# A change to a kernel

A Trainium2 kernel in raw Bass. Each change is traced through the code before it is run; then its result is given, and at the end why.

## The inputs

The reference program's inputs, by name, type and shape:

~~~text
x: float32 [8, 100, 256]
ctx_512: float32 [8, 1444, 64]
L0_xattn_Wq: float32 [256, 256]
L0_xattn_Wkv_expand: float32 [512, 64]
L0_xattn_Wout: float32 [256, 256]
L0_ffn_router_w: float32 [8, 256]
L0_ffn_gate_up_proj: float32 [8, 256, 1024]
L0_ffn_down_proj: float32 [8, 512, 256]
L0_ffn_shared_gate_w: float32 [256, 512]
L0_ffn_shared_up_w: float32 [256, 512]
L0_ffn_shared_down_w: float32 [512, 256]
L1_xattn_Wq: float32 [2048, 256]
L1_xattn_w_kc_q: float32 [16, 128, 192]
L1_xattn_w_kc_kv: float32 [16, 128, 64]
L1_xattn_W_qr: float32 [16, 192, 64]
L1_xattn_W_kr: float32 [16, 64, 64]
L1_xattn_Wo: float32 [256, 2048]
L1_ffn_w_gate: float32 [1024, 256]
L1_ffn_w_up: float32 [1024, 256]
L1_ffn_w_down: float32 [256, 1024]
L1_ffn_ln_weight: float32 [1024]
~~~

## The kernel

This version passes the check below. Parts that the changes do not touch are left out, as marked.

~~~python
from contextlib import ExitStack
import concourse.bass as bass
from concourse import mybir
F32 = mybir.dt.float32
F32R = mybir.dt.float32r
BF16 = mybir.dt.bfloat16
ALU = mybir.AluOpType
ACT = mybir.ActivationFunctionType
AX = mybir.AxisListType
B, S, D = 8, 100, 256
T = B * S
HT = T // 2
DC = D // 128
LC, CD = 1444, 64
NH, HD = 16, 16
HS = 32
HG = 4
NG = NH // HG
NE, FI = 8, 512
FM = FI // 128
QK, QB, RD = 128, 192, 64
KT = 12
KP = -(-LC // KT)
KL = LC - (KP - 1) * KT
GH = NH // 2
GQ = GH * S
MT = -(-NH * S // 128)
MN = 482
MSTART = (0, 481, 962)
F1 = 1024
FC = F1 // 128
SLOTS = NG * KT
LAG = 3
KEEP_AT, TURN_AT, SPREAD_AT = 3, 4, 5
X_SLOT = 0
KEY_SLOT = (7, 9, 11)
BIG_SLOT = (1, 4, 7, 10)
LAT_SLOT = (4, 7, 10, 12)
M_SLOT = (14, 18, 22, 24, 26, 28, 30, 32, 34, 36, 37, 39, 40)
MX_SLOT = 42
OUT_SLOT = 8
XQ_SLOT, GU_SLOT = 17, (19, 21)
SQ_SLOT, QH_SLOT = 22, (25, 27, 29, 31)
HQ_SLOT, DOWN_SLOT = 35, 38
X4_SLOT, H_NORM_SLOT = 12, 24
ROTATE_SLOT = (4, 5, 7, 8, 10, 11)
LN_EPS, RMS_EPS, Q_EPS, Q_MAX = 1e-5, 1e-6, 1e-5, 127.0
ROUND = 12582912.0
MASKED = -1e30
ITEMS = (NE + 1) * FM * 2
EBUF = 3
PT_BUF, PS_BUF = 3, 4
KV_BUF = 3
def key_rows(t):
    return KP if t < KL else KP - 1
def key_start(t):
    return t * KP if t <= KL else KL * KP + (t - KL) * (KP - 1)
def m_rows(i):
    return min(128, NH * S - 128 * i)
def max_bank(b, i):
    return 0 if b == 0 and i % 2 else 4
def build(nc, x, ctx_in, wq0, wkv0, wout0, router, gate_up, down, sh_gate, sh_up, sh_down,
          wq1, kcq, kckv, wqr, wkr, wo1, fg, fu, fd, lnw, rope_q, rope_kc, rope_ks, out):
    with ExitStack() as ctx:
        def sem(name):
            return ctx.enter_context(nc.semaphore(name))
        total = 212544
        slab_at = -(-nc.sbuf_base // 64) * 64
        ctx.enter_context(nc.sbuf_tensor("slab", [128, total // 4 + 16], F32))
        cursor = [0]
        def size_of(shape, dt):
            n = 2 if dt == BF16 else 4
            for d in shape[1:]:
                n *= d
            return -(-n // 32) * 32
        def place(name, shape, dt=F32):
            at = cursor[0]
            cursor[0] += size_of(shape, dt)
            assert cursor[0] <= total, (name, cursor[0])
            return nc.alloc_sbuf_tensor_at(name, shape, dt, offset=slab_at + at)
# ... lines 81 to 124 left out
        wo_n = place("wo_n", [128, DC, NH * QK])
        woT = [place(f"woT{i}", [QK, 2, D]) for i in range(2)]
        end_1 = cursor[0]
        cursor[0] = after_fixed
        wq1_n = place("wq1_n", [QK, NH, D])
        kcq_n = place("kcq_n", [QK, NH, QB])
        fw = place("fw", [128, 2 * F1])
        fq = [place(f"fq{i}", [128, 2 * F1], BF16) for i in range(3)]
        end_2 = cursor[0]
        cursor[0] = after_fixed
        kv = [place(f"kv{i}", [KP, KT, 2 * CD + 1], F32R) for i in range(KV_BUF)]
        craw = [place(f"craw{i}", [KP, KT, CD]) for i in range(2)]
        ropekc = place("ropekc", [KP, KT, CD])
        ropeks = place("ropeks", [KP, KT, CD])
        kcos = place("kcos", [KP, 2, CD])
        ksin = place("ksin", [KP, 2, CD])
        kraw = place("kraw", [KP, 2, CD])
        ctu = place("ctu", [128, GQ])
        ct = place("ct", [128, GQ])
        lnw_b = place("lnw_b", [S, F1])
        sums = [place(f"sums{i}", [CD + 1, HT]) for i in range(2)]
        y = [place(f"y{i}", [S, D]) for i in range(2)]
        end_3 = cursor[0]
        after_stage = max(end_1, end_2, end_3)
        cursor[0] = after_stage
        xnT = place("xnT", [128, DC, T])
        xn = place("xn", [S, B, D])
        wqT = place("wqT", [128, DC, NG, 128])
# ... lines 153 to 165 left out
        cursor[0] = turned_once
# ... lines 167 to 171 left out
        cursor[0] = turned_once
        oT = place("oT", [128, DC, S])
        ao = place("ao", [S, D])
        cursor[0] = after_stage + size_of([128, DC, T], F32)
# ... lines 176 to 182 left out
        cursor[0] = after_stage + 3 * size_of([128, DC, T], F32)
        yT = place("yT", [128, DC, T])
        cursor[0] = after_stage
# ... lines 186 to 205 left out
        ps = ctx.enter_context(nc.psum_tensor("ps", [128, 8, 512], F32))
# ... lines 207 to 211 left out
        tails_set = sem("tails_set")
        ld_rk, ld_lnw = sem("ld_rk"), sem("ld_lnw")
# ... lines 214 to 220 left out
        qb_product, qb_kept_a, qb_kept_v = sem("qb_product"), sem("qb_kept_a"), sem("qb_kept_v")
# ... lines 222 to 233 left out
            sem("sc_turned"), sem("sc_kept"), sem("sc_spread"), sem("sc_spread_kept"))
        xr_ready, gu_done, silu_done, h_ready, down_done = (
            sem("xr_ready"), sem("gu_done"), sem("silu_done"), sem("h_ready"), sem("down_done"))
        y_kept_a, y_kept_v, y_turned, x2_ready = sem("y_kept_a"), sem("y_kept_v"), sem("y_turned"), sem("x2_ready")
        var3_ready, rstd3_ready, xn3_ready, x3_turned, x3_kept = (
            sem("var3_ready"), sem("rstd3_ready"), sem("xn3_ready"), sem("x3_turned"), sem("x3_kept"))
        craw_clear, kv_ready, k_turned, k_kept = (
            sem("craw_clear"), sem("kv_ready"), sem("k_turned"), sem("k_kept"))
        qbig_done, rope_done, q_done, q_hi, q_lo = (
            sem("qbig_done"), sem("rope_done"), sem("q_done"), sem("q_hi"), sem("q_lo"))
        m_done, m_reduced, m_turned, m_kept = sem("m_done"), sem("m_reduced"), sem("m_turned"), sem("m_kept")
        max_row = [sem(f"max_row{i}") for i in range(2)]
        s_done, ph_ready, pl_ready, pv_done = (
            sem("s_done"), sem("ph_ready"), sem("pl_ready"), sem("pv_done"))
# ... lines 248 to 257 left out
        SET_UP = 7 + NE
        ST1 = 16
        block = ctx.enter_context(nc.Block())
        def load_expert(sp, e):
            g, d, s = egu[e % EBUF], edn[e % EBUF], ld_e[e % EBUF]
            if e == 0:
                sp.dma_start(g[:, :, 0:FI], sh_gate.rearrange("(c p) n -> p c n", p=128)).then_inc(s, 16)
                sp.dma_start(g[:, :, FI:2 * FI], sh_up.rearrange("(c p) n -> p c n", p=128)).then_inc(s, 16)
                sp.dma_start(d[:, :, :], sh_down.rearrange("(m p) n -> p m n", p=128)).then_inc(s, 16)
            else:
                sp.dma_start(g[:, :, :], gate_up[e - 1].rearrange("(c p) n -> p c n", p=128)).then_inc(s, 16)
                sp.dma_start(d[:, :, :], down[e - 1].rearrange("(m p) n -> p m n", p=128)).then_inc(s, 16)
        def load_ternary(sp, i):
            if i:
                sp.wait_ge(w_scaled, i)
            dst = fw[:, :].rearrange("p (r n) -> p r n", r=2 if i == 2 else FC)
            sp.dma_start(dst, (fg, fu, fd)[i].rearrange("(r p) n -> p r n", p=128)).then_inc(ld_f[i], 16)
        def expert_loaded(e):
            return 32 * (e // EBUF + 1) + (16 if e % EBUF == 0 else 0)
        def load_keys(sp, b):
            if b >= 2:
                sp.wait_ge(kv_ready, KT // 2 * (b - 1))
            c = craw[b % 2]
            sp.dma_start(c[0:KP - 1, :, :], ctx_in[b, 0:(KP - 1) * KT, :].rearrange("(p t) d -> p t d", t=KT)).then_inc(ld_craw[b % 2], 16)
            sp.dma_start(c[KP - 1:KP, 0:KL, :], ctx_in[b, (KP - 1) * KT:LC, :].rearrange("(p t) d -> p t d", t=KL)).then_inc(ld_craw[b % 2], 16)
        def store_y(sp, b):
            sp.wait_ge(y_ready, b + 1)
            sp.dma_start(out[b], y[b % 2][:, :]).then_inc(y_stored[b % 2], 16)
        @block.sync
        def _(sp):
# ... lines 288 to 303 left out
            sp.wait_ge(out0_done, B)
            sp.wait_ge(o0_kept, B)
            sp.wait_ge(x1_ready, B)
            sp.wait_ge(xn2_turned, B)
            for e in range(EBUF):
                load_expert(sp, e)
            load_ternary(sp, 1)
            for e in range(EBUF, NE + 1):
                sp.wait_ge(down_done, 2 * FM * (e - EBUF + 1))
                load_expert(sp, e)
                if e == 5:
                    load_ternary(sp, 2)
            sp.wait_ge(qb_product, NH)
            sp.wait_ge(fq_turned, 6)
            sp.dma_start(ropekc[0:KP - 1, :, :], rope_kc[0:(KP - 1) * KT, :].rearrange("(p t) d -> p t d", t=KT)).then_inc(ld_rk, 16)
            sp.dma_start(ropeks[0:KP - 1, :, :], rope_ks[0:(KP - 1) * KT, :].rearrange("(p t) d -> p t d", t=KT)).then_inc(ld_rk, 16)
            sp.dma_start(lnw_b[:, :], lnw.rearrange("(a n) -> a n", a=1).to_broadcast([S, F1])).then_inc(ld_lnw, 16)
            sp.wait_ge(craw_clear, 2)
            sp.dma_start(ropekc[KP - 1:KP, 0:KL, :], rope_kc[(KP - 1) * KT:LC, :].rearrange("(p t) d -> p t d", t=KL)).then_inc(ld_rk, 16)
            sp.dma_start(ropeks[KP - 1:KP, 0:KL, :], rope_ks[(KP - 1) * KT:LC, :].rearrange("(p t) d -> p t d", t=KL)).then_inc(ld_rk, 16)
            load_keys(sp, 0)
            load_keys(sp, 1)
            for b in range(B):
                sp.wait_ge(m_kept, b + 1)
                if b >= 2:
                    sp.wait_ge(s_done, SLOTS * (b - 1))
                row = ql[b % 2][CD:CD + 1, :].bitcast(F32)
                for i0, n in ((0, MT - 1), (MT - 1, 1)):
                    w = m_rows(i0)
                    sp.dma_start(row[:, 128 * i0:128 * i0 + n * w].rearrange("a (i q) -> a i q", q=w),
# ... lines 334 to 340 left out
            for i in range(2):
                sp.wait_ge(y_stored[i], 16 * B // 2)
        def rotate_keys(pool, step, b, j):
            c, k = craw[b % 2], kv[b % KV_BUF]
            h = CD // 2
            r, t = slice(0, key_rows(2 * j)), slice(2 * j, 2 * j + 2)
            if j == 0:
                pool.wait_ge(ld_craw[b % 2], 32 * (b // 2 + 1))
                if b >= KV_BUF:
                    pool.wait_ge(pv_done, SLOTS * (b - KV_BUF + 1))
            nc.gpsimd.tensor_tensor(kcos[r, :, :], c[r, t, :], ropekc[r, t, :], ALU.mult)
            nc.gpsimd.tensor_tensor(ksin[r, :, 0:h], c[r, t, h:CD], ropeks[r, t, 0:h], ALU.mult)
            step(nc.gpsimd.tensor_tensor(ksin[r, :, h:CD], c[r, t, 0:h], ropeks[r, t, h:CD], ALU.mult))
            step(nc.gpsimd.tensor_tensor(kraw[r, :, :], kcos[r, :, :], ksin[r, :, :], ALU.add))
            step(nc.gpsimd.tensor_copy(k[r, t, CD:2 * CD], kraw[r, :, :]))
            nc.gpsimd.tensor_tensor(k[r, t, 0:CD], kraw[r, :, :], k[r, t, CD:2 * CD].bitcast(F32), ALU.subtract)\
                .then_inc(kv_ready, 1)
            pool.wait_ge(kv_ready, KT // 2 * b + j + 1)
        def norm_x4(pool, power, b):
            pool.wait_ge(var4_ready, b + 1)
            power(rstd4[:, :], veps4[:, :], S).then_inc(rstd4_ready, 1)
        def norm_h(pool, power, b):
            pool.wait_ge(varh_ready, b + 1)
            power(rstdh[:, :], vh[:, :], S).then_inc(rstdh_ready, 1)
        @block.gpsimd
        def _(pool):
            steps = [0]
            def step(ins):
                steps[0] += 1
                ins.then_inc(pool_step, 1)
                pool.wait_ge(pool_step, steps[0])
            def power(dst, src, rows):
                return nc.gpsimd.tensor_tensor(dst, src, mhalf[0:rows, 0:src.shape[1]], ALU.pow)
            step(nc.gpsimd.memset(ident[:, :], 0.0))
            step(nc.gpsimd.affine_select(out=ident[:, :], in_=ident[:, :], compare_op=ALU.not_equal, fill=1.0,
                                         base=0, pattern=[[-1, 128]], channel_multiplier=1))
            nc.gpsimd.tensor_copy(ident_bf[:, :], ident[:, :]).then_inc(set_up, 1)
            nc.gpsimd.memset(mhalf[:, :], -0.5).then_inc(set_up, 1)
            nc.gpsimd.memset(ones[:, :], 1.0).then_inc(set_up, 1)
            nc.gpsimd.memset(wqT[:, :, :, :], 0.0).then_inc(set_up, 1)
            nc.gpsimd.memset(wkT[:, :, :], 0.0).then_inc(set_up, 1)
            nc.gpsimd.memset(vaug[:, :, :, HD:HD + 1], 1.0).then_inc(set_up, 1)
            for e in range(NE):
                nc.gpsimd.memset(order[:, e:e + 1], float(NE - e)).then_inc(set_up, 1)
            step(nc.gpsimd.memset(mask[:, :], 0.0))
            nc.gpsimd.affine_select(out=mask[:, :], in_=mask[:, :], compare_op=ALU.is_ge, fill=MASKED,
# ... lines 387 to 390 left out
            for i in range(B + 2):
                if i < B:
                    pool.wait_ge(s0_max, i + 1)
                    nc.gpsimd.tensor_tensor(sm[i % 2][:, :, :], sm[i % 2][:, :, :],
                                            mx0[i % 2][:, :].unsqueeze(2).to_broadcast([S, NH, S]),
                                            ALU.subtract).then_inc(s0_shifted, 1)
                if i >= 2:
                    b = i - 2
                    pool.wait_ge(var2_ready, b + 1)
                    power(rstd[:, b:b + 1], veps[:, b:b + 1], S).then_inc(rstd2_ready, 1)
            for i in range(3):
                pool.wait_ge(w_abs, i + 1)
                nc.gpsimd.partition_all_reduce(wsum[:, i:i + 1], wcol[:, i:i + 1], 128,
                                               bass.bass_isa.ReduceOp.add).then_inc(w_mean, 1)
                pool.wait_ge(w_quant, 2 * i + 1)
                step(nc.gpsimd.tensor_scalar(fw[:, :], fw[:, :], winv[:, i:i + 1], 1.0, ALU.mult, ALU.min))
                step(nc.gpsimd.tensor_scalar(fw[:, :], fw[:, :], -1.0, ROUND, ALU.max, ALU.add))
                nc.gpsimd.tensor_scalar(fq[i][:, :], fw[:, :], ROUND, None, ALU.subtract).then_inc(w_scaled, 1)
                pool.wait_ge(w_scaled, i + 1)
                pool.wait_ge(w_quant, 2 * i + 2)
            pool.wait_ge(var3_ready, 1)
            power(rstd[:, :], veps[:, :], S).then_inc(rstd3_ready, 1)
            pool.wait_ge(qb_product, NH)
            pool.wait_ge(fq_turned, 6)
            pool.wait_ge(ld_rk, 32)
            for i in range(KV_BUF):
                step(nc.gpsimd.memset(kv[i][:, :, 2 * CD:2 * CD + 1].bitcast(F32), 1.0))
            for i in range(2):
                nc.gpsimd.memset(craw[i][:, :, :], 0.0).then_inc(craw_clear, 1)
                step(nc.gpsimd.memset(nmx[i][:, :], 0.0))
                nc.gpsimd.memset(kh1[i][CD:CD + 1, :].bitcast(F32), 1.0).then_inc(tails_set, 1)
                pool.wait_ge(tails_set, i + 1)
            pool.wait_ge(ld_rk, 64)
            for b in range(2):
                for j in range(KT // 2):
                    rotate_keys(pool, step, b, j)
            for b in range(B):
                for s in range(SLOTS):
                    k = SLOTS * b + s
                    pool.wait_ge(ph_ready, k + 1)
                    if k >= PS_BUF:
                        pool.wait_ge(pv_done, k - PS_BUF + 1)
                    r = slice(0, key_rows(k % KT))
                    nc.gpsimd.tensor_tensor(pl[k % PS_BUF][r, :], pt[k % PT_BUF][r, :], ph[k % PS_BUF][r, :].bitcast(F32),
                                            ALU.subtract).then_inc(pl_ready, 1)
                    if b and s == X4_SLOT:
# ... lines 437 to 447 left out
        def _(pe):
            mm, turn = nc.tensor.matmul, nc.tensor.transpose
            def job_bank(n):
                if n >= 4:
                    pe.wait_ge(w_kept, n - 3)
                return ps[:, 4 + n % 4, :]
# ... lines 454 to 487 left out
            def proj_bank():
                if job >= 4:
                    pe.wait_ge(proj_kept_v if job % 2 else proj_kept_a, (job - 4) // 2 + 1)
                return ps[:, job % 4, :]
            for n in range(2):
# ... lines 493 to 512 left out
            def stage_turn(i):
                pe.wait_ge(st_kept, i + 1 if i < 2 else i - 1 + 2)
                o = ps[:, 4 + i % 2, :]
                if i < 8:
# ... lines 517 to 550 left out
            for step in range(B + 3):
# ... lines 552 to 582 left out
                if 2 <= step <= B + 1:
                    b = step - 2
                    pe.wait_ge(ao_ready, b + 1)
                    if b:
                        pe.wait_ge(xn2_kept, b - 1) if b > 1 else None
                        pe.wait_ge(x1_ready, b)
                    for c in range(DC):
# ... lines 590 to 595 left out
                if step >= 3:
                    b = step - 3
                    pe.wait_ge(xn2_ready, b + 1)
                    pe.wait_ge(x1_ready, min(b + 2, B))
                    for c in range(DC):
                        last = turn(ps[:, 7, S * c:S * c + S], xn[:, b, 128 * c:128 * c + 128], ident[0:S, 0:S])
# ... lines 602 to 611 left out
            for h in range(NH):
                if h >= 4:
                    pe.wait_ge(qb_kept_v if h % 2 else qb_kept_a, (h - 4) // 2 + 1)
                for c in range(DC):
                    last = mm(ps[:, h % 4, QB * c:QB * c + QB], wq1_n[:, h, 128 * c:128 * c + 128], kcq_n[:, h, :],
                              start=True, stop=True)
                last.then_inc(qb_product, 1)
            pe.wait_ge(score_ready, 1)
            for b in range(B):
# ... lines 621 to 658 left out
            for b in range(B):
                if b >= 4:
                    pe.wait_ge(x2_ready, b - 3)
                for c in range(DC):
                    last = turn(ps[0:S, 4 + b % 4, 128 * c:128 * c + 128], yT[:, c, S * b:S * b + S], ident[:, :])
# ... lines 664 to 679 left out
            def turn_x3(b):
                pe.wait_ge(xn3_ready, b + 1)
                for c in range(DC):
                    last = turn(ps[:, 4, S * c:S * c + S], xn3[:, 128 * c:128 * c + 128], ident[0:S, 0:S])
                last.then_inc(x3_turned, 1)
            def q_big(b, g):
                if g == 0:
                    pe.wait_ge(x3_kept, b + 1)
                if NG * b + g:
                    pe.wait_ge(rope_done, NG * b + g)
                for i in range(HG):
                    h = HG * g + i
                    for c in range(DC):
                        mm(ps[:, 4, S * i:S * i + S], wqb[:, c, h, 0:128], x3T[:, c, :], start=c == 0, stop=c == DC - 1)
                for i in range(HG // 2):
                    h = HG * g + 2 * i
                    for c in range(DC):
                        last = mm(ps[:, 5, S * i:S * i + S], wqt[:, c, h:h + 2, :].rearrange("p h q -> p (h q)"),
                                  x3T[:, c, :], start=c == 0, stop=c == DC - 1)
                last.then_inc(qbig_done, 1)
            def q_latent(b, g):
                k = NG * b + g
                pe.wait_ge(rope_done, k + 1)
                if k:
                    pe.wait_ge(q_lo, k)
                if g == 2 and b >= 2:
                    pe.wait_ge(x3_ready, b - 1)
                for i in range(HG):
                    h = HG * g + i
                    for j in range(3):
                        last = mm(ps[0:CD, 6, S * i:S * i + S], amat[:, h, j, :],
                                  xyz[k % 2][:, j, i, :], start=j == 0, stop=j == 2)
                last.then_inc(q_done, 1)
            def turn_keys(b, j):
                pe.wait_ge(kv_ready, KT // 2 * b + 2 * j + 2)
                if 3 * b + j:
                    pe.wait_ge(k_kept, 3 * b + j)
                if j == 0 and b >= 2:
                    pe.wait_ge(c_ready, NG * (b - 1))
                for t in range(4 * j, 4 * j + 4):
                    at = key_start(t) - key_start(4 * j)
                    last = turn(ps[:, 7, at:at + key_rows(t)], kv[b % KV_BUF][0:key_rows(t), t, 0:2 * CD].bitcast(F32),
                                ident[0:key_rows(t), 0:key_rows(t)])
                last.then_inc(k_turned, 1)
            def max_tile(b, i):
                k = MT * b + i
                if i == 0:
                    pe.wait_ge(q_lo, NG * (b + 1))
                    pe.wait_ge(k_kept, 3 * (b + 1))
                behind = 2 if b == 0 and i else 1
                if k >= behind:
                    pe.wait_ge(m_reduced, k - behind + 1)
                w = m_rows(i)
                for n in range(3):
                    last = mm(ps[0:w, max_bank(b, i) + n, 0:MN], qh[b % 2][:, 128 * i:128 * i + w],
                              khl[b % 2][:, MSTART[n]:MSTART[n] + MN], start=True, stop=True)
                last.then_inc(m_done, 1)
            def turn_max(b):
                pe.wait_ge(tails_set, 2)
                pe.wait_ge(m_reduced, MT * (b + 1))
                turn(ps[0:MT, 6, 0:128], nmx[b % 2][:, :], ident[:, :]).then_inc(m_turned, 1)
            def scores(k):
                b, c, t = k // SLOTS, k // KT % NG, k % KT
                if k % SLOTS == 0:
                    pe.wait_ge(max_row[b % 2], 32 * (b // 2 + 1))
                if k >= 2:
                    pe.wait_ge(ph_ready, k - 1)
                keys = slice(key_start(t), key_start(t) + key_rows(t))
                for lhs, rhs, first in ((khl[b % 2], qh[b % 2], True), (kh1[b % 2], ql[b % 2], False)):
                    last = mm(ps[0:key_rows(t), k % 2, 0:HT], lhs[:, keys], rhs[:, HT * c:HT * c + HT],
                              start=first, stop=not first)
                last.then_inc(s_done, 1)
            def values(k):
                b, t, q = k // SLOTS, k % KT, k // KT
                pe.wait_ge(ph_ready, k + 1)
                if t == 0 and q >= 2:
                    pe.wait_ge(c_kept, q - 1)
                r, bank = slice(0, key_rows(t)), ps[:, 2 + q % 2, 0:HT]
                w, hi, lo = kv[b % KV_BUF], ph[k % PS_BUF], pl[k % PS_BUF]
                mm(bank[0:CD + 1, :], w[r, t, CD:2 * CD + 1], hi[r, :], start=t == 0, stop=False)
                mm(bank[0:CD, :], w[r, t, 0:CD], hi[r, :], start=False, stop=False)
                pe.wait_ge(pl_ready, k + 1)
                mm(bank[0:CD + 1, :], w[r, t, CD:2 * CD + 1], lo[r, :], start=False, stop=t == KT - 1).then_inc(pv_done, 1)
            def turn_sums(q):
                pe.wait_ge(sums_kept, q + 1)
                if q:
                    pe.wait_ge(c_ready, q)
                if q % NG == 0 and q // NG + 1 < B:
                    pe.wait_ge(k_kept, 3 * (q // NG + 2))
                for i in range(HG):
                    last = mm(ps[0:S, 7, i:i + 1], sums[q % 2][CD:CD + 1, S * i:S * i + S], ones[CD:CD + 1, 0:1],
                              start=True, stop=True)
                last.then_inc(sums_turned, 1)
            def spread_sums(q):
                a = q % NG // 2
                pe.wait_ge(sums_inverted, q + 1)
                for i in range(HG):
                    last = mm(ps[CD * a:CD * a + CD, 7, S * i:S * i + S], inv[q % 2][:, i:i + 1].to_broadcast([S, CD]),
                              ident[0:S, 0:S], start=True, stop=True)
                last.then_inc(sum_spread, 1)
            def attention_out(b):
                pe.wait_ge(c_ready, NG * (b + 1))
                if b + 2 < B:
                    pe.wait_ge(q_lo, NG * (b + 2) + 2)
                for h in range(GH):
                    last = mm(ps[0:S, 6, 0:D], ct[:, S * h:S * h + S], bmat[:, h, :], start=h == 0, stop=h == GH - 1)
                last.then_inc(o_done, 1)
            def maxima_read(b, s):
                if b + 2 < B:
                    pe.wait_ge(m_reduced, MT * (b + 2) + sum(x < s for x in M_SLOT))
            def turn_xq(b):
                pe.wait_ge(xq_ready, b + 1)
                maxima_read(b, XQ_SLOT)
                o = ps[:, 4, :].bitcast(BF16)
                for c in range(DC):
                    last = turn(o[:, S * c:S * c + S], xq[:, 128 * c:128 * c + 128], ident_bf[0:S, 0:S])
                last.then_inc(xq_turned, 1)
# ... lines 797 to 812 left out
            def turn_hq(b):
                pe.wait_ge(hq_ready, b + 1)
                maxima_read(b, HQ_SLOT)
                o = ps[:, 4, :].bitcast(BF16)
                for f in range(FC):
                    last = turn(o[:, S * f:S * f + S], hq[:, 128 * f:128 * f + 128], ident_bf[0:S, 0:S])
                last.then_inc(hq_turned, 1)
            def ffn_down(b):
                pe.wait_ge(hq_kept, b + 1)
                maxima_read(b, DOWN_SLOT)
                for f in range(FC):
                    last = mm(ps[0:S, 5, 0:D], hqT[:, f, :], wdT[:, f, :], start=f == 0, stop=f == FC - 1)
                last.then_inc(down1_done, 1)
            def feed_forward_read(b, s):
                if s > XQ_SLOT:
                    pe.wait_ge(xq_kept, b + 1)
                if s > GU_SLOT[1]:
                    pe.wait_ge(h1_part, 2 * b + 2)
                if s > HQ_SLOT:
                    pe.wait_ge(hq_kept, b + 1)
                if s > DOWN_SLOT:
                    pe.wait_ge(y_ready, b + 1)
            turn_x3(0)
            q_big(0, 0)
            turn_keys(0, 0)
            for g in range(1, NG):
                q_big(0, g)
                q_latent(0, g - 1)
                if g < 3:
                    turn_keys(0, g)
            q_latent(0, NG - 1)
            pe.wait_ge(tails_set, 2)
            for i in range(MT):
                max_tile(0, i)
            turn_max(0)
            for b in range(B):
                pe.wait_ge(m_kept, b + 1)
                if b >= 2:
                    pe.wait_ge(y_ready, b - 1)
                for s in range(SLOTS):
# ... lines 853 to 899 left out
        def _(act):
            def keep(dst, src, **more):
                return nc.scalar.activation(dst, src, ACT.Copy, **more)
            act.wait_ge(set_up, SET_UP)
# ... lines 904 to 970 left out
            for h in range(0, NH, 2):
                act.wait_ge(qb_product, h + 1)
                o = ps[:, h % 4, 0:DC * QB].rearrange("p (c q) -> p c q", c=DC)
                keep(wqb[:, :, h, :], o[:, :, 0:128])
# ... lines 975 to 996 left out
            def keep_x3(b):
                act.wait_ge(x3_turned, b + 1)
                keep(x3T[:, :, :].rearrange("p c q -> p (c q)"), ps[:, 4, 0:DC * S]).then_inc(x3_kept, 1)
            def keep_q(b, g):
                k = NG * b + g
                act.wait_ge(q_done, k + 1)
                if g == 0 and b >= 2:
                    act.wait_ge(s_done, SLOTS * (b - 1))
                for p in (0, CD):
                    last = nc.scalar.activation(qh[b % 2][p:p + CD, HT * g:HT * g + HT], ps[0:CD, 6, 0:HT], ACT.Copy)
                last.then_inc(q_hi, 1)
            def keep_keys(b, j):
                act.wait_ge(k_turned, 3 * b + j + 1)
                if j == 0 and b >= 2:
                    act.wait_ge(s_done, SLOTS * (b - 1))
                k0 = key_start(4 * j)
                n = key_start(4 * j + 4) - k0
                keep(khl[b % 2][:, k0:k0 + n], ps[:, 7, 0:n])
                keep(kh1[b % 2][0:CD, k0:k0 + n], ps[CD:128, 7, 0:n]).then_inc(k_kept, 1)
            def keep_max(b):
                act.wait_ge(m_turned, b + 1)
                if b >= 2:
                    act.wait_ge(max_row[b % 2], 32 * (b // 2))
                nc.scalar.activation(nmr[b % 2][:, :], ps[0:MT, 6, 0:128], ACT.Copy).then_inc(m_kept, 1)
            def keep_context(q):
                act.wait_ge(pv_done, KT * (q + 1))
                if q >= 2:
                    act.wait_ge(sums_turned, q - 1)
                if q >= NG:
                    act.wait_ge(c_ready, q - NG + 1)
                keep(sums[q % 2][CD:CD + 1, :], ps[CD:CD + 1, 2 + q % 2, 0:HT]).then_inc(sums_kept, 1)
                a = q % NG // 2
                keep(ctu[CD * a:CD * a + CD, HT * (q % 2):HT * (q % 2) + HT], ps[0:CD, 2 + q % 2, 0:HT]).then_inc(c_kept, 1)
            def keep_xq(b):
                act.wait_ge(xq_turned, b + 1)
                o = ps[:, 4, :].bitcast(BF16)
                keep(xqT[:, :, :].rearrange("p c q -> p (c q)"), o[:, 0:DC * S]).then_inc(xq_kept, 1)
            def silu_gate(b):
                act.wait_ge(g_done, b + 1)
                if b:
                    act.wait_ge(hq_ready, b)
                nc.scalar.activation(sg1[:, :].rearrange("p (n q) -> p n q", n=2), ps[0:S, 5:7, :], ACT.Silu,
                                     scale=qsc[:, 2:3]).then_inc(silu1_done, 1)
            def square_h(b):
                act.wait_ge(h1_part, 2 * b + 2)
                nc.scalar.activation(sg1[:, :], h1[:, :], ACT.Square, accum_out=ssq[:, 0:1]).then_inc(h1_square, 1)
            def turn_hq(b):
                act.wait_ge(hq_turned, b + 1)
                o = ps[:, 4, :].bitcast(BF16)
                keep(hqT[:, :, :].rearrange("p f q -> p (f q)"), o[:, 0:FC * S]).then_inc(hq_kept, 1)
            keep_x3(0)
            keep_keys(0, 0)
            for g in range(1, NG):
                keep_q(0, g - 1)
                if g < 3:
                    keep_keys(0, g)
            keep_q(0, NG - 1)
            keep_max(0)
            for b in range(B):
                for s in range(SLOTS):
                    k = SLOTS * b + s
                    act.wait_ge(s_done, k + 1)
                    if k >= PT_BUF:
# ... lines 1060 to 1091 left out
        def _(dve):
            steps = [0]
            tt, ts, stt = nc.vector.tensor_tensor, nc.vector.tensor_scalar, nc.vector.scalar_tensor_tensor
            def step(ins):
                steps[0] += 1
                ins.then_inc(dve_step, 1)
                dve.wait_ge(dve_step, steps[0])
# ... lines 1099 to 1163 left out
            def over(v):
                return v.unsqueeze(2).to_broadcast([S, B, NE])
# ... lines 1166 to 1173 left out
            for h in range(1, NH, 2):
                dve.wait_ge(qb_product, h + 1)
                o = ps[:, h % 4, 0:DC * QB].rearrange("p (c q) -> p c q", c=DC)
                nc.vector.tensor_copy(wqb[:, :, h, :], o[:, :, 0:128])
# ... lines 1178 to 1180 left out
            def scaled_x(e):
                dve.wait_ge(sc_spread_kept, e)
                if e >= 3:
                    dve.wait_ge(gu_done, 2 * FM * (e - 1))
                tt(xr[e % 2][:, :, :], xnT[:, :, :], scB[:, e - 1, :].unsqueeze(1).to_broadcast([128, DC, T]),
                   ALU.mult).then_inc(xr_ready, 1)
            def weight_mean(i):
                dve.wait_ge(ld_f[i], 16)
                nc.vector.tensor_reduce(wcol[:, i:i + 1], fw[:, :], AX.X, ALU.add, apply_absolute_value=True)\
                  .then_inc(w_abs, 1)
                dve.wait_ge(w_mean, i + 1)
                step(ts(wmean[:, i:i + 1], wsum[:, i:i + 1], 1.0 / (F1 * D), Q_EPS, ALU.mult, ALU.max))
                nc.vector.reciprocal(winv[:, i:i + 1], wmean[:, i:i + 1]).then_inc(w_quant, 2)
# ... lines 1194 to 1205 left out
            for n in range(2):
                dve.wait_ge(down_done, ITEMS - 1 + n)
                nc.vector.tensor_copy(yT[:, 1, HT * n:HT * n + HT], ps[:, 2 + n, 0:HT]).then_inc(y_kept_v, 1)
            for b in range(B):
                dve.wait_ge(y_turned, b + 1)
                tt(x_sb[:, b, :], x_sb[:, b, :], ps[0:S, 4 + b % 4, 0:D], ALU.add).then_inc(x2_ready, 1)
            dve.wait_ge(x2_ready, B)
            for b in range(B):
                last = nc.vector.bn_stats(stats[:, b, :], x_sb[:, b, :])
            step(last)
            for b in range(B):
                last = nc.vector.bn_aggr(mv[:, b, :], stats[:, b, :])
            step(last)
            ts(veps[:, :], mv[:, :, 1], LN_EPS, None, ALU.add).then_inc(var3_ready, 1)
            dve.wait_ge(rstd3_ready, 1)
            def norm_x3(b):
                if b:
                    dve.wait_ge(x3_turned, b)
                ts(xn3[:, :], x_sb[:, b, :], mv[:, b, 0:1], rstd[:, b:b + 1], ALU.subtract, ALU.mult).then_inc(xn3_ready, 1)
            def rope(b, g):
                k = NG * b + g
                dve.wait_ge(qbig_done, k + 1)
                if k >= 2:
                    dve.wait_ge(q_done, k - 1)
                o = xyz[k % 2]
                for j in range(2):
                    tt(o[:, j, :, :], ps[:, 4, 0:HT].rearrange("p (i q) -> p i q", i=HG),
                       ropeq[:, j, :].unsqueeze(1).to_broadcast([128, HG, S]), ALU.mult)
                for j in range(2):
                    for a in range(2):
                        last = tt(o[CD * j:CD * j + CD, 2, a:HG:2, :],
                                  ps[CD * a:CD * a + CD, 5, 0:HT // 2].rearrange("p (i q) -> p i q", i=HG // 2),
                                  ropeq[CD * a:CD * a + CD, 2 + j, :].unsqueeze(1).to_broadcast([CD, HG // 2, S]), ALU.mult)
                last.then_inc(rope_done, 1)
            def low_q(b, g):
                k = NG * b + g
                cols = slice(HT * g, HT * g + HT)
                dve.wait_ge(q_hi, k + 1)
                tt(ql[b % 2][0:CD, cols], ps[0:CD, 6, 0:HT], qh[b % 2][0:CD, cols].bitcast(F32), ALU.subtract).then_inc(q_lo, 1)
            def reduce_max(b, i):
                dve.wait_ge(m_done, MT * b + i + 1)
                w = m_rows(i)
                if i == 0 and b >= 2:
                    dve.wait_ge(m_turned, b - 1)
                nc.vector.tensor_reduce(nmx[b % 2][0:w, i:i + 1], ps[0:w, max_bank(b, i):max_bank(b, i) + 3, 0:MN], AX.XY, ALU.max, negate=True)\
                  .then_inc(m_reduced, 1)
            def invert_sums(q):
                dve.wait_ge(sums_turned, q + 1)
                if q >= 2:
                    dve.wait_ge(sum_spread, q - 1)
                nc.vector.reciprocal(inv[q % 2][:, :], ps[0:S, 7, 0:HG]).then_inc(sums_inverted, 1)
            def divide(q):
                dve.wait_ge(sum_spread, q + 1)
                dve.wait_ge(c_kept, q + 1)
                if q >= NG and q % NG == 0:
                    dve.wait_ge(o_done, q // NG)
                a = q % NG // 2
                p, cols = slice(CD * a, CD * a + CD), slice(HT * (q % 2), HT * (q % 2) + HT)
                tt(ct[p, cols], ctu[p, cols], ps[p, 7, 0:HT], ALU.mult).then_inc(c_ready, 1)
            def residual(b):
                dve.wait_ge(o_done, b + 1)
                tt(x_sb[:, b, :], x_sb[:, b, :], ps[0:S, 6, 0:D], ALU.add).then_inc(x3_ready, 1)
                dve.wait_ge(x3_ready, b + 1)
                step(nc.vector.bn_stats(stats4[:, :], x_sb[:, b, :]))
                step(nc.vector.bn_aggr(mv4[:, :], stats4[:, :]))
                ts(veps4[:, :], mv4[:, 1:2], LN_EPS, None, ALU.add).then_inc(var4_ready, 1)
            def quantise_x(b):
# ... lines 1273 to 1283 left out
                ts(qsc[:, 3:4], qsc[:, 4:5], 1.0 / Q_MAX, wmean[0:S, 1:2], ALU.mult, ALU.mult)
                ts(xq[:, :], xn4[:, :], ROUND, Q_MAX, ALU.subtract, ALU.min).then_inc(xq_ready, 1)
            def hidden(b, half):
                dve.wait_ge(silu1_done, b + 1)
                dve.wait_ge(u_done, 2 * b + half + 1)
                cols = slice(512 * half, 512 * half + 512)
                stt(h1[:, cols], ps[0:S, 4, :], qsc[:, 3:4], sg1[:, cols], ALU.mult, ALU.mult).then_inc(h1_part, 1)
            def hidden_norm(b):
                dve.wait_ge(h1_square, b + 1)
                ts(vh[:, :], ssq[:, 0:1], 1.0 / F1, RMS_EPS, ALU.mult, ALU.add).then_inc(varh_ready, 1)
            def quantise_h(b, part):
# ... lines 1295 to 1305 left out
                else:
                    if b:
                        dve.wait_ge(hq_turned, b)
                    ts(hq[:, :], h1[:, :], ROUND, Q_MAX, ALU.subtract, ALU.min).then_inc(hq_ready, 1)
            def result(b):
                dve.wait_ge(down1_done, b + 1)
                if b >= 2:
                    dve.wait_ge(y_stored[b % 2], 16 * (b // 2))
                stt(y[b % 2][:, :], ps[0:S, 5, 0:D], qsc[:, 0:1], x_sb[:, b, :], ALU.mult, ALU.add).then_inc(y_ready, 1)
            norm_x3(0)
            dve.wait_ge(ld_const, 16)
            dve.wait_ge(ld_lnw, 16)
            rope(0, 0)
            for g in range(1, NG):
                rope(0, g)
                low_q(0, g - 1)
            low_q(0, NG - 1)
            norm_x3(1)
            dve.wait_ge(tails_set, 2)
            for i in range(MT):
                reduce_max(0, i)
            for b in range(B):
                for s in range(SLOTS):
                    if (b or s >= KT) and s % KT == TURN_AT:
                        invert_sums(NG * b + s // KT - 1)
                    if (b or s >= KT) and s % KT == SPREAD_AT:
                        divide(NG * b + s // KT - 1)
                    if b + 1 < B:
# ... lines 1334 to 1364 left out
def rope_tables():
    import numpy as np
    def table(length, dim):
        inv = (np.float32(1.0) / np.power(np.float32(10000.0), np.arange(0, dim, 2, dtype=np.float32) / np.float32(dim))).astype(np.float32)
        f = np.arange(length, dtype=np.float32)[:, None] * inv[None, :]
        return np.repeat(np.sin(f), 2, axis=-1), np.repeat(np.cos(f), 2, axis=-1)
# ... lines 1371 to 1376 left out
    rope_q[:, 2] = np.tile(cos_q[:, 128:QB].T, (2, 1))
    rope_q[:, 3] = np.tile(turned[:, 128:QB].T, (2, 1))
# ... lines 1379 to 1381 left out
_INS = ['x', 'ctx_512', 'L0_xattn_Wq', 'L0_xattn_Wkv_expand', 'L0_xattn_Wout', 'L0_ffn_router_w',
# ... lines 1383 to 1385 left out
def kernel(**inputs):
# ... lines 1387 to 1393 left out
    for name in _INS + list(tables):
        a = _np.ascontiguousarray(tables[name] if name in tables else inputs[name])
        arrays[f"in_{name}_dram"] = a
        args.append(nc.dram_tensor(f"in_{name}_dram", a.shape, _mybir.dt.from_np(a.dtype), kind="ExternalInput").ap())
    args.append(nc.dram_tensor("out_0_dram", (B, S, D), F32, kind="ExternalOutput").ap())
# ... lines 1399 to 1402 left out
~~~

## The check

Each version is built for the chip and then run in the instruction-level simulator with its race detector on. The run must end, and the outputs must be finite and agree with the reference within bounds. A version can fail by a data race, a semaphore race, a deadlock, NaN or inf, wrong values, a read of memory that it has not written, or a refusal by the build. The simulator fills memory that was never written with NaN and refuses most reads of bytes that still belong to an earlier tile.

## Change 1, to the kernel above

~~~diff
--- before.py
+++ after.py
@@ -57,8 +57,11 @@
     return t * KP if t <= KL else KL * KP + (t - KL) * (KP - 1)
 def m_rows(i):
     return min(128, NH * S - 128 * i)
+FREE_FROM = next(i for i in range(MT) if (128 * (i + 1) - 1) // HT + 1 == NG)
 def max_bank(b, i):
-    return 0 if b == 0 and i % 2 else 4
+    return 4 if b or (i >= FREE_FROM and i % 2) else 0
+def groups_for(i):
+    return (min(128 * (i + 1), NH * S) - 1) // HT + 1
 def build(nc, x, ctx_in, wq0, wkv0, wout0, router, gate_up, down, sh_gate, sh_up, sh_down,
           wq1, kcq, kckv, wqr, wkr, wo1, fg, fu, fd, lnw, rope_q, rope_kc, rope_ks, out):
     with ExitStack() as ctx:
@@ -128,22 +131,26 @@
         cursor[0] = after_fixed
         wq1_n = place("wq1_n", [QK, NH, D])
         kcq_n = place("kcq_n", [QK, NH, QB])
+        after_qb = cursor[0]
         fw = place("fw", [128, 2 * F1])
         fq = [place(f"fq{i}", [128, 2 * F1], BF16) for i in range(3)]
         end_2 = cursor[0]
         cursor[0] = after_fixed
-        kv = [place(f"kv{i}", [KP, KT, 2 * CD + 1], F32R) for i in range(KV_BUF)]
+        kv = [place(f"kv{i}", [KP, KT, 2 * CD + 1], F32R) for i in range(2)]
         craw = [place(f"craw{i}", [KP, KT, CD]) for i in range(2)]
         ropekc = place("ropekc", [KP, KT, CD])
         ropeks = place("ropeks", [KP, KT, CD])
         kcos = place("kcos", [KP, 2, CD])
         ksin = place("ksin", [KP, 2, CD])
         kraw = place("kraw", [KP, 2, CD])
+        y = [place(f"y{i}", [S, D]) for i in range(2)]
+        assert cursor[0] <= after_qb
+        cursor[0] = after_qb
+        kv += [place(f"kv{i}", [KP, KT, 2 * CD + 1], F32R) for i in range(2, KV_BUF)]
         ctu = place("ctu", [128, GQ])
         ct = place("ct", [128, GQ])
         lnw_b = place("lnw_b", [S, F1])
         sums = [place(f"sums{i}", [CD + 1, HT]) for i in range(2)]
-        y = [place(f"y{i}", [S, D]) for i in range(2)]
         end_3 = cursor[0]
         after_stage = max(end_1, end_2, end_3)
         cursor[0] = after_stage
@@ -237,8 +244,8 @@
         y_kept_a, y_kept_v, y_turned, x2_ready = sem("y_kept_a"), sem("y_kept_v"), sem("y_turned"), sem("x2_ready")
         var3_ready, rstd3_ready, xn3_ready, x3_turned, x3_kept = (
             sem("var3_ready"), sem("rstd3_ready"), sem("xn3_ready"), sem("x3_turned"), sem("x3_kept"))
-        craw_clear, kv_ready, k_turned, k_kept = (
-            sem("craw_clear"), sem("kv_ready"), sem("k_turned"), sem("k_kept"))
+        kv_ready, k_turned, k_kept = (
+            sem("kv_ready"), sem("k_turned"), sem("k_kept"))
         qbig_done, rope_done, q_done, q_hi, q_lo = (
             sem("qbig_done"), sem("rope_done"), sem("q_done"), sem("q_hi"), sem("q_lo"))
         m_done, m_reduced, m_turned, m_kept = sem("m_done"), sem("m_reduced"), sem("m_turned"), sem("m_kept")
@@ -307,22 +314,20 @@
             sp.wait_ge(xn2_turned, B)
             for e in range(EBUF):
                 load_expert(sp, e)
+            sp.wait_ge(qb_product, NH)
+            for dst, src in ((ropekc, rope_kc), (ropeks, rope_ks)):
+                sp.dma_start(dst[0:KP - 1, :, :], src[0:(KP - 1) * KT, :].rearrange("(p t) d -> p t d", t=KT)).then_inc(ld_rk, 16)
+                sp.dma_start(dst[KP - 1:KP, 0:KL, :], src[(KP - 1) * KT:LC, :].rearrange("(p t) d -> p t d", t=KL)).then_inc(ld_rk, 16)
+            load_keys(sp, 0)
+            load_keys(sp, 1)
             load_ternary(sp, 1)
             for e in range(EBUF, NE + 1):
                 sp.wait_ge(down_done, 2 * FM * (e - EBUF + 1))
                 load_expert(sp, e)
                 if e == 5:
                     load_ternary(sp, 2)
-            sp.wait_ge(qb_product, NH)
             sp.wait_ge(fq_turned, 6)
-            sp.dma_start(ropekc[0:KP - 1, :, :], rope_kc[0:(KP - 1) * KT, :].rearrange("(p t) d -> p t d", t=KT)).then_inc(ld_rk, 16)
-            sp.dma_start(ropeks[0:KP - 1, :, :], rope_ks[0:(KP - 1) * KT, :].rearrange("(p t) d -> p t d", t=KT)).then_inc(ld_rk, 16)
             sp.dma_start(lnw_b[:, :], lnw.rearrange("(a n) -> a n", a=1).to_broadcast([S, F1])).then_inc(ld_lnw, 16)
-            sp.wait_ge(craw_clear, 2)
-            sp.dma_start(ropekc[KP - 1:KP, 0:KL, :], rope_kc[(KP - 1) * KT:LC, :].rearrange("(p t) d -> p t d", t=KL)).then_inc(ld_rk, 16)
-            sp.dma_start(ropeks[KP - 1:KP, 0:KL, :], rope_ks[(KP - 1) * KT:LC, :].rearrange("(p t) d -> p t d", t=KL)).then_inc(ld_rk, 16)
-            load_keys(sp, 0)
-            load_keys(sp, 1)
             for b in range(B):
                 sp.wait_ge(m_kept, b + 1)
                 if b >= 2:
@@ -398,6 +403,13 @@
                     b = i - 2
                     pool.wait_ge(var2_ready, b + 1)
                     power(rstd[:, b:b + 1], veps[:, b:b + 1], S).then_inc(rstd2_ready, 1)
+            pool.wait_ge(qb_product, NH)
+            for i in range(2):
+                step(nc.gpsimd.memset(kv[i][:, :, 2 * CD:2 * CD + 1].bitcast(F32), 1.0))
+            pool.wait_ge(ld_rk, 64)
+            for b in range(2):
+                for j in range(KT // 2):
+                    rotate_keys(pool, step, b, j)
             for i in range(3):
                 pool.wait_ge(w_abs, i + 1)
                 nc.gpsimd.partition_all_reduce(wsum[:, i:i + 1], wcol[:, i:i + 1], 128,
@@ -410,20 +422,13 @@
                 pool.wait_ge(w_quant, 2 * i + 2)
             pool.wait_ge(var3_ready, 1)
             power(rstd[:, :], veps[:, :], S).then_inc(rstd3_ready, 1)
-            pool.wait_ge(qb_product, NH)
             pool.wait_ge(fq_turned, 6)
-            pool.wait_ge(ld_rk, 32)
-            for i in range(KV_BUF):
+            for i in range(2, KV_BUF):
                 step(nc.gpsimd.memset(kv[i][:, :, 2 * CD:2 * CD + 1].bitcast(F32), 1.0))
             for i in range(2):
-                nc.gpsimd.memset(craw[i][:, :, :], 0.0).then_inc(craw_clear, 1)
                 step(nc.gpsimd.memset(nmx[i][:, :], 0.0))
                 nc.gpsimd.memset(kh1[i][CD:CD + 1, :].bitcast(F32), 1.0).then_inc(tails_set, 1)
                 pool.wait_ge(tails_set, i + 1)
-            pool.wait_ge(ld_rk, 64)
-            for b in range(2):
-                for j in range(KT // 2):
-                    rotate_keys(pool, step, b, j)
             for b in range(B):
                 for s in range(SLOTS):
                     k = SLOTS * b + s
@@ -724,11 +729,11 @@
             def max_tile(b, i):
                 k = MT * b + i
                 if i == 0:
-                    pe.wait_ge(q_lo, NG * (b + 1))
                     pe.wait_ge(k_kept, 3 * (b + 1))
-                behind = 2 if b == 0 and i else 1
-                if k >= behind:
-                    pe.wait_ge(m_reduced, k - behind + 1)
+                if i == 0 or b == 0:
+                    pe.wait_ge(q_lo, NG * b + (NG if b else groups_for(i)))
+                if k:
+                    pe.wait_ge(m_reduced, k - 1 if b == 0 and i >= FREE_FROM else k)
                 w = m_rows(i)
                 for n in range(3):
                     last = mm(ps[0:w, max_bank(b, i) + n, 0:MN], qh[b % 2][:, 128 * i:128 * i + w],
@@ -832,18 +837,23 @@
                     pe.wait_ge(hq_kept, b + 1)
                 if s > DOWN_SLOT:
                     pe.wait_ge(y_ready, b + 1)
+            pe.wait_ge(x2_ready, B)
+            turn_keys(0, 0)
             turn_x3(0)
             q_big(0, 0)
-            turn_keys(0, 0)
-            for g in range(1, NG):
-                q_big(0, g)
-                q_latent(0, g - 1)
-                if g < 3:
-                    turn_keys(0, g)
-            q_latent(0, NG - 1)
+            turn_keys(0, 1)
+            q_big(0, 1)
+            q_latent(0, 0)
+            turn_keys(0, 2)
             pe.wait_ge(tails_set, 2)
-            for i in range(MT):
-                max_tile(0, i)
+            for g in range(NG):
+                if g + 2 < NG:
+                    q_big(0, g + 2)
+                if g + 1 < NG:
+                    q_latent(0, g + 1)
+                for i in range(MT):
+                    if groups_for(i) == g + 1:
+                        max_tile(0, i)
             turn_max(0)
             for b in range(B):
                 pe.wait_ge(m_kept, b + 1)
@@ -1044,13 +1054,13 @@
                 act.wait_ge(hq_turned, b + 1)
                 o = ps[:, 4, :].bitcast(BF16)
                 keep(hqT[:, :, :].rearrange("p f q -> p (f q)"), o[:, 0:FC * S]).then_inc(hq_kept, 1)
+            keep_keys(0, 0)
             keep_x3(0)
-            keep_keys(0, 0)
+            keep_keys(0, 1)
+            keep_q(0, 0)
+            keep_keys(0, 2)
             for g in range(1, NG):
-                keep_q(0, g - 1)
-                if g < 3:
-                    keep_keys(0, g)
-            keep_q(0, NG - 1)
+                keep_q(0, g)
             keep_max(0)
             for b in range(B):
                 for s in range(SLOTS):
@@ -1209,8 +1219,7 @@
             for b in range(B):
                 dve.wait_ge(y_turned, b + 1)
                 tt(x_sb[:, b, :], x_sb[:, b, :], ps[0:S, 4 + b % 4, 0:D], ALU.add).then_inc(x2_ready, 1)
-            dve.wait_ge(x2_ready, B)
-            for b in range(B):
+                dve.wait_ge(x2_ready, b + 1)
                 last = nc.vector.bn_stats(stats[:, b, :], x_sb[:, b, :])
             step(last)
             for b in range(B):
@@ -1316,14 +1325,19 @@
             dve.wait_ge(ld_const, 16)
             dve.wait_ge(ld_lnw, 16)
             rope(0, 0)
-            for g in range(1, NG):
-                rope(0, g)
-                low_q(0, g - 1)
-            low_q(0, NG - 1)
+            rope(0, 1)
+            low_q(0, 0)
+            for g in range(NG):
+                if g + 2 < NG:
+                    rope(0, g + 2)
+                if g + 1 < NG:
+                    low_q(0, g + 1)
+                if g == 0:
+                    dve.wait_ge(tails_set, 2)
+                for i in range(MT):
+                    if groups_for(i) == g + 1:
+                        reduce_max(0, i)
             norm_x3(1)
-            dve.wait_ge(tails_set, 2)
-            for i in range(MT):
-                reduce_max(0, i)
             for b in range(B):
                 for s in range(SLOTS):
                     if (b or s >= KT) and s % KT == TURN_AT:
~~~

### Trace

1. The diff, hunk by hunk.
 - `max_bank`, new `FREE_FROM` and `groups_for`: PSUM banks of the maxima tiles at b=0.
 - SBUF: `kv[0..1]`, `craw`, `ropekc`, `ropeks`, `kcos`, `ksin`, `kraw` and `y` go over `wq1_n`/`kcq_n`; `kv[2]`, `ctu`, `ct`, `lnw_b` and `sums` start at `after_qb`.
 - `craw_clear` and the `craw` memsets are removed.
 - SP: rope tables and keys 0, 1 load after `qb_product`, before `load_ternary(sp, 1)`.
 - Pool: `rotate_keys` for b=0, 1 precedes the ternary loop.
 - `max_tile`: new `q_lo` and `m_reduced` waits.
 - PE, ACT and DVE prologues are reordered; `norm_x3(1)` moves after the maxima.
 - `bn_stats` joins the `x2_ready` loop.

2. Space. `wq1_n` is 16·256·4 = 16384 and `kcq_n` is 16·192·4 = 12288, so `after_qb` is at +28672. One kv is 12·129·4 = 6192, padded to 6208; two are 12416. Two `craw` (3072 each) give 18560, two rope tables 24704, three 512-byte scratches 26240, `y` 28288. The assert holds by 384 bytes. From 28672: kv[2] 6208, `ctu`/`ct` 6400, `lnw_b` 4096, `sums` 3200 give 48576. Stage 2 ends at 28672 + 8192 + 12288 = 49152, which is higher; the old stage 3 was 48192. `after_stage` does not move.

3. Do early rotations overwrite live weights? All the moved bytes lie within `wq1_n` and `kcq_n`, both on 128 partitions. Their printed reads are the `mm(ps[:, h % 4, ...], wq1_n..., kcq_n...)` calls, each head's last incrementing `qb_product`. SP and Pool both wait `qb_product, NH` = 16. The Trainium skill's tensor engine page states that MATMULs start and complete in program order, so 16 covers every head. `fw` and `fq` begin at +28672 and are untouched by this early group.

4. Are the later overlays safe? kv[2] lies over `fw`; `lnw_b` at +12608 from `after_qb` lies over `fq[1]` and `fq[2]`. The kv[2] memset and the `lnw_b` load still follow `wait_ge(fq_turned, 6)`. Pool's last `fw` read is closed by `pool.wait_ge(w_scaled, i + 1)`. `ctu` and `sums` are written after `pv_done`, which depends on `pl_ready`, issued by Pool after those waits.

5. Does the lost `craw` memset expose unwritten rows? KP = 121 and KL = 1444 − 120·12 = 4. The DMAs write rows 0..119 for all t and row 120 for t 0..3. `rotate_keys` takes `key_rows(2 * j)`: 121 for j = 0, 1 (t 0..3), 120 for j = 2..5. The tables have the same shape. `turn_keys` and `values` also use `key_rows(t)`. Row 120 at t ≥ 4 is never read, so no clear is needed.

6. Counts. `ld_rk` receives four DMAs, 64, and its only wait is 64, so no partial wait remains. `ld_craw[i]` receives 32 and is waited at 32. The kv ones column is set under `step` for kv[0] and kv[1] before rotation. Inside a rotation, each dependent Pool operation follows a `step`, and the closing `kv_ready` wait (1..6, then 7..12) guards scratch reuse.

7. Can the earlier Pool work close a cycle? Pool waits for `qb_product` and SP's loads. SP needs `qb_product`, then issues keys before `load_ternary(sp, 1)` waits `w_scaled`. PE's product loop waits on `qb_kept_a/v`, whose DVE copies precede `weight_mean` in code. PE waits for `score_ready` only after all heads. Thus DVE may be delayed at `w_mean`, but nothing the earlier Pool work needs lies behind that wait. The hidden SP lines must hold the `wq1_n` load, since the printed SP tail, old and new, holds none; no new edge precedes them.

8. `bn_stats` in the loop: `dve.wait_ge(x2_ready, b + 1)` completes batch b's add before its statistics. `step(last)` after the loop still waits on b=7, and the DVE queue is FIFO. PE's turn of y for b ≥ 4 needs `x2_ready, b - 3`, already produced by earlier trips.

9. `turn_keys(0, 0)` now writes bank 7 first. y's transposes used banks 4..7, and the new `pe.wait_ge(x2_ready, B)` drains all DVE reads. ACT's `keep_keys(0, 0)` may now write `khl`/`kh1` before x3 exists; where these lie is partly hidden. It follows `k_turned`, hence all `yT` turns and the finished experts; the `stats` placement is not printed, and no line shows an overlap.

10. ACT against PE. PE: keys 0, x3, q_big 0, keys 1, q_big 1, q_latent 0, keys 2. ACT: keys 0, x3, keys 1, q 0, keys 2. Each order agrees: `turn_keys(0,1)` waits `k_kept` 1, and `turn_keys(0,2)` waits 2. DVE's rope 0, rope 1, low_q 0 feed q_big 1 (`rope_done` 1), q_latent 0 and later calls.

11. Tile groups: (128(i+1)−1)//400+1 gives tiles 0–2 in group 1, 3–5 in 2, 6–8 in 3, 9–12 in 4 (the last capped at 1600). `FREE_FROM` = 9. Trip g=0: PE issues q_big 2 (`rope_done` 2), q_latent 1 (`q_lo` 1), tiles 0–2; DVE runs rope 2 (`qbig_done` 3, `q_done` 1), low_q 1, the tails wait, reductions 0–2. Trip g=1: q_big 3 and q_latent 2 (`q_lo` 2) meet rope 3 (`q_done` 2) and low_q 2. Trip g=2: q_latent 3 needs `q_lo` 3, from the preceding DVE trip. The last trip is tiles 9–12 only. PE produces before DVE consumes throughout.

12. Bank reuse. Tiles 0–8 use banks 0–2 with `m_reduced` ≥ k: full serialisation, while q uses 4–6. Tile 9 enters banks 4–6 after `q_lo` 4, so ropes, `keep_q` and `low_q` have finished there; it waits `m_reduced` 8. Tile 10 in bank 0 waits 9, covering tile 8. Tile 11 in bank 4 waits 10, covering tile 9; tile 12 waits 11, covering tile 10. At b=1, i=0, k=13 waits 13. DVE uses the same `max_bank`.

13. Is each tile's `qh` complete? Tile 3 spans columns 384..511, groups 0 and 1, and waits `q_lo` 2; `low_q` follows `q_hi`, so ACT's halves are written. Tile 12 waits 4. `khl` is covered by `k_kept` 3. `turn_max(0)` waits `m_reduced` 13 before writing bank 6.

14. `norm_x3(1)` needs only `x3_turned` 1; its reader, the next batch's x3 transpose, waits `xn3_ready` 2. Nothing in PE's b=0 prologue waits on it, so the move cannot stall the maxima.

15. Forecast: no fault follows from the printed lines. The riskiest new access is key DMA and rotation over `wq1_n`/`kcq_n` while the experts still run, closed by `wait_ge(qb_product, NH)` on both queues. The tile 9 bank switch is next, closed by its `q_lo` 4 wait. What remains is the hidden overlay of `khl`.

Verdict before the run: it passes the check (chance of passing: 86 in 100).

### Result

The version passed the check.

## Why change 1 passed

A near version failed with a data race:

~~~text
PsumBankConflict: PSUM bank conflict (core 0): PE WRITE(ps) and the earlier DVE READ(ps) both use PSUM bank 7, partitions 0-31, and nothing orders them: the earlier instruction is DVE instruction #255 and engine PE is only synchronized with DVE instructions through #251.
Prior Instruction I-12666 : DVE TensorTensor wait:S[y_turned]>=8 out=[dt.float32@x_sb_49_set+1792:[[2048, 100], [1, 256]]] in=[dt.float32@x_sb_49_set+1792:[[2048, 100], [1, 256]], dt.float32@ps_set+3584:[[4096, 100], [1, 256]]] op=AluOpType.add  update:S[x2_ready]++1
[cut]
~~~

From that version to this one:

~~~diff
--- before.py
+++ after.py
@@ -838,4 +838,5 @@
                 if s > DOWN_SLOT:
                     pe.wait_ge(y_ready, b + 1)
+            pe.wait_ge(x2_ready, B)
             turn_keys(0, 0)
             turn_x3(0)
@@ -1219,6 +1220,5 @@
                 dve.wait_ge(y_turned, b + 1)
                 tt(x_sb[:, b, :], x_sb[:, b, :], ps[0:S, 4 + b % 4, 0:D], ALU.add).then_inc(x2_ready, 1)
-            dve.wait_ge(x2_ready, B)
-            for b in range(B):
+                dve.wait_ge(x2_ready, b + 1)
                 last = nc.vector.bn_stats(stats[:, b, :], x_sb[:, b, :])
             step(last)
~~~

PE's first write to bank 7 after the y transposes could most easily have broken. Those transposes go to `ps[0:S, 4 + b % 4, ...]`, so b=7 sits in bank 7, and DVE's `x2_ready` add reads it. The change issues `turn_keys(0, 0)`, which writes `ps[:, 7, ...]`, before `turn_x3(0)`. Its own waits, `kv_ready` 2 here, say nothing about that read.

In the kernel before the change, `turn_x3(0)` came first. Its `xn3_ready` wait follows DVE's variance work and all eight adds, so it covered bank 7 for the later `turn_keys(0, 0)`.

The near version lacked `pe.wait_ge(x2_ready, B)`. PE's last `x2_ready` wait was then `b - 3` = 4 at b=7, covering the adds of b=0 to 3. The message names the add waiting `S[y_turned]>=8`, the b=7 add, as #255, and PE as synchronized only through #251, four adds back. The added line waits for all 8.

The rule is in the message and the Trainium skill's PSUM page: two engines must not touch one bank and quadrant at once, even on different bytes. On a chip the near version would risk that collision (not run).

The trace in hindsight. The forecast was right. Step 9 decided it: it saw that bank 7 is written first by `turn_keys(0, 0)` and that `pe.wait_ge(x2_ready, B)` drains the DVE reads. The space sums (28288 within 28672, 48576 below 49152), the tile groups 0–2, 3–5, 6–8, 9–12 and the `m_reduced` waits recount correctly. Step 15 ranked the key loads over `wq1_n`/`kcq_n` as riskiest; the near run showed the bank 7 order to be the place that broke. Step 7 inferred the hidden `wq1_n` load, and step 9 left the `khl` placement open; the pass shows no simulated fault from either, but settles nothing about the chip.

To carry over. When a PE write to a PSUM bank is moved ahead of another PE job, check which of that job's waits had ordered the bank's previous reader, and that the moved write now comes after a wait that covers every such read.
